# A change to a kernel

A Trainium2 kernel in raw Bass. Each change is traced through the code before it is run; then its result is given, and at the end why.

## The inputs

The reference program's inputs, by name, type and shape:

~~~text
x: float32 [4, 256, 256]
fside_BxSxS_0: float32 [4, 256, 256]
cond_512: float32 [4, 64]
L0_cond_w: float32 [256]
L0_cond_u: float32 [256]
L0_attn_Wq: float32 [2048, 256]
L0_attn_bq: float32 [2048]
L0_attn_Wk: float32 [512, 256]
L0_attn_bk: float32 [512]
L0_attn_Wv: float32 [512, 256]
L0_attn_bv: float32 [512]
L0_attn_Wo: float32 [256, 2048]
L0_attn_bo: float32 [256]
L0_attn_key_weights: float32 [32]
L0_cond2_w: float32 [256]
L0_cond2_u: float32 [256]
L0_ffn_gate_w: float32 [8, 256]
L0_ffn_w_gate: float32 [8, 256, 176]
L0_ffn_w_up: float32 [8, 256, 176]
L0_ffn_w_down: float32 [8, 176, 256]
L0_ffn_shgate_w: float32 [256]
L0_ffn_shw_gate: float32 [256, 352]
L0_ffn_shw_up: float32 [256, 352]
L0_ffn_shw_down: float32 [352, 256]
L1_cond_w: float32 [256]
L1_cond_u: float32 [256]
L1_attn_w1: float32 [320, 256]
L1_attn_b1: float32 [320]
L1_attn_conv_w: float32 [320, 320, 4]
L1_attn_conv_b: float32 [320]
L1_attn_wa: float32 [320, 320]
L1_attn_ba: float32 [320]
L1_attn_wx: float32 [320, 320]
L1_attn_bx: float32 [320]
L1_attn_lam: float32 [320]
L1_attn_w2: float32 [256, 320]
L1_attn_b2: float32 [256]
L1_cond2_w: float32 [256]
L1_cond2_u: float32 [256]
L1_ffn_wg: float32 [256, 8]
L1_ffn_fc1_w: float32 [8, 256, 1024]
L1_ffn_fc1_b: float32 [8, 1024]
L1_ffn_fc2_w: float32 [8, 1024, 256]
L1_ffn_fc2_b: float32 [8, 256]
L2_cond_w: float32 [256]
L2_cond_u: float32 [256]
L2_attn_Wq: float32 [256, 2048]
L2_attn_Wk: float32 [256, 2048]
L2_attn_Wv: float32 [256, 2048]
L2_attn_Wo: float32 [2048, 256]
L2_attn_bo: float32 [256]
L2_cond2_w: float32 [256]
L2_cond2_u: float32 [256]
L2_ffn_weight: float32 [256, 256]
L2_ffn_scale_weight: float32 [256]
L2_ffn_bias: float32 [256]
L3_cond_w: float32 [256]
L3_cond_u: float32 [256]
L3_attn_time_decay: float32 [256]
L3_attn_time_first: float32 [256]
L3_attn_time_mix_k: float32 [1, 1, 256]
L3_attn_time_mix_v: float32 [1, 1, 256]
L3_attn_time_mix_r: float32 [1, 1, 256]
L3_attn_Wk: float32 [256, 256]
L3_attn_Wv: float32 [256, 256]
L3_attn_Wr: float32 [256, 256]
L3_attn_Wo: float32 [256, 256]
L3_cond2_w: float32 [256]
L3_cond2_u: float32 [256]
L3_ffn_gate_w: float32 [8, 256]
L3_ffn_w_gate: float32 [8, 256, 176]
L3_ffn_w_up: float32 [8, 256, 176]
L3_ffn_w_down: float32 [8, 176, 256]
L3_ffn_sw_gate: float32 [256, 704]
L3_ffn_sw_up: float32 [256, 704]
L3_ffn_sw_down: float32 [704, 256]
L3_ffn_shared_gate_w: float32 [256, 1]
~~~

## The kernel

This version passes the check below. Parts that the changes do not touch are left out, as marked.

~~~python
from contextlib import ExitStack
import numpy as np
import concourse.bass as bass
from concourse import mybir
P = 128
NB, T, C = 4, 256, 256
NT = NB * T
CH = C // P
HALF = NT // 2
NL = 8
NP = CH * NB
HALF_FIRST = (0, 1, 4, 5, 2, 3, 6, 7)
# ... lines 13 to 15 left out
NE, EH = 8, 176
L0_SH, L3_SH = 352, 704
R1, TAPS = 320, 4
FF, CAP = 1024, 256
# ... lines 20 to 40 left out
class Steps:
    def __init__(self, eng, sem):
        self.eng, self.sem, self.base, self.n = eng, sem, 0, 0
    def mark(self, ins):
        self.n += 1
        return ins.then_inc(self.sem, 1)
    def wait(self):
        self.eng.wait_ge(self.sem, self.base + self.n)
    def link(self, ins):
        self.mark(ins)
        self.wait()
# ... lines 52 to 57 left out
def build_program(nc, io):
    outer = ExitStack()
    def sem(name):
        return outer.enter_context(nc.semaphore(name))
    def keep(name, shape, dt=F32):
        return outer.enter_context(nc.sbuf_tensor(name, shape, dt))
    xT = keep("xT", [P, CH, NT])
    xin = keep("xin", [P, CH, NT])
# ... lines 66 to 70 left out
    gain = keep("gain", [P, NB])
    mod = keep("mod", [P, 3, CH, NT])
# ... lines 73 to 77 left out
    terms = keep("terms", [P, 2, 2, T])
    sums = keep("sums", [P, 2, 2, T])
# ... lines 80 to 82 left out
    uk_ready = sem("uk_ready")
    euk_ready = sem("euk_ready")
# ... lines 85 to 96 left out
    dstep, astep, pstep = steps["dve"], steps["act"], steps["pool"]
# ... lines 98 to 102 left out
    def part(x, i):
        return x[:, :, :].rearrange("p c t -> p (c t)")[:, ds(i * T, T)]
    def turn_of(l, i):
        if l < 2:
            return NP * l + HALF_FIRST.index(i)
        group = next(g for g in TOGETHER if l in g)
        return NP * group[0] + len(group) * i + l - group[0]
    def piece_scan(dve, l, i, k, step):
        if step == 0:
            dve.tensor_scalar(uk[:, k, :], part(fside, i), vec("u", NP * l + i), 30.0, ALU.add, ALU.min).then_inc(uk_ready, 1)
            return
        dec = decay[:, ds(NP * l + i, 1)]
        kind, src = ((0, ekv), (1, ek))[(step - 1) // 2]
        if step % 2:
            dve.tensor_tensor_scan(scans[:, k, kind, 0, :], dec.to_broadcast([P, T]), part(src, i), 0.0, ALU.mult, ALU.add)
            return
        ins = dve.tensor_tensor_scan(scans[:, k, kind, 1, 0:T - 1][:, ::-1], part(src, i)[:, 1:T][:, ::-1],
# ... lines 120 to 123 left out
        for step in range(5):
            piece_scan(dve, l, i, k, step)
    def piece_act(act, l, i, k):
        act.wait_ge(uk_ready, turn_of(l, i) + 1)
        act.activation(terms[:, k, 1, :], uk[:, k, :], ACT.Exp).then_inc(euk_ready, 1)
    def piece_sum(pool, l, i, k, step):
        if step == 0:
            pool.wait_ge(euk_ready, turn_of(l, i) + 1)
            pool.wait_ge(scans_ready, turn_of(l, i) + 1)
            pstep.mark(pool.tensor_tensor(sums[:, k, :, :], scans[:, k, :, 0, :], scans[:, k, :, 1, :], ALU.add))
        elif step == 1:
            pstep.mark(pool.tensor_tensor(terms[:, k, 0, :], terms[:, k, 1, :], part(fside, i), ALU.mult))
        else:
            pstep.wait()
            pool.tensor_tensor(sums[:, k, :, :], sums[:, k, :, :], terms[:, k, :, :], ALU.add).then_inc(sums_ready, 1)
    def piece_pool(pool, l, i, k):
        for step in range(3):
            piece_sum(pool, l, i, k, step)
    PIECE_POOL_STEPS = 2
    def piece_quotient(dve, l, i, k, step):
# ... lines 144 to 161 stand in the diff
        pool.tensor_tensor(terms[:, k, 0, :], terms[:, k, 1, :], part(fside, i), ALU.mult).then_inc(bonus_ready, 1)
    def first_total(pe, p, total):
        k = p % 2
        pe.wait_ge(scans_ready, p + 1)
        pe.matmul(total, ident[:, :], scans[:, k, :, 0, :], start=True, stop=False)
        pe.matmul(total, ident[:, :], scans[:, k, :, 1, :], start=False, stop=False)
        pe.wait_ge(bonus_ready, p + 1)
        pe.matmul(total, ident[:, :], terms[:, k, :, :], start=False, stop=True).then_inc(sums_ready, 1)
    def first_scans(dve, p):
        for step in range(1, 5):
            piece_scan(dve, 0, HALF_FIRST[p], p % 2, step)
    def first_quotient(dve, p, total):
        i, k = HALF_FIRST[p], p % 2
        den = sums[:, k, 1, :]
        dve.wait_ge(sums_ready, p + 1)
        dstep.mark(dve.tensor_scalar(den, total[:, T:2 * T], 1e-8, None, ALU.max))
        if p + 2 < NP:
            piece_scan(dve, 0, HALF_FIRST[p + 2], k, 0)
        dstep.wait()
        dstep.link(dve.reciprocal(den, den))
        dstep.mark(dve.tensor_tensor(part(mod[:, 0], i), total[:, 0:T], den, ALU.mult))
    def block_dve(dve, l):
        for i in range(NP):
# ... lines 185 to 187 left out
        piece_finish(dve, l, NP - 1, (NP - 1) % 2)
    def block_act(act, l):
        for i in range(NP):
            piece_act(act, l, i, i % 2)
    def block_pool(pool, l):
        for i in range(NP):
# ... lines 194 to 203 left out
    def condition_half(dve, l, sig, h):
        dve.wait_ge(sig_ready, 2 * l + h + 1)
        for b in (2 * h, 2 * h + 1):
            c = slice(b * T, (b + 1) * T)
            ins = dve.scalar_tensor_tensor(out=xin[:, :, c], in0=sig[:, :, c], scalar=gain[:, b:b + 1],
                                           in1=mod[:, l % 3, :, c], op0=ALU.mult, op1=ALU.mult)
        ins.then_inc(xin_ready, 1)
    def quarter(x, n):
        return x[:, n % 2, n // 2 * HALF:(n // 2 + 1) * HALF]
    def quarter_act(act, l, n):
        act.activation(quarter(xin, n), quarter(xT, n), ACT.Sigmoid).then_inc(sig_ready, 1)
    def added_act(act, l, n):
        act.wait_ge(x_added, ADDED[l - 1] + n + 1)
        quarter_act(act, l, n)
    def quarter_dve(dve, l, n):
# ... lines 219 to 225 stand in the diff
    chosen_dram = nc.dram_tensor("chosen_out_scratch", (2 * NT, C), F32, kind="Internal").ap()
    chosen_zeroed = sem("chosen_zeroed")
    l0_weights = ExitStack()
    wkvq = l0_weights.enter_context(nc.sbuf_tensor("wkvq", [P, 512 + 1024], F32))
    ps_s = l0_weights.enter_context(nc.psum_tensor("ps_s", [P, 2, 1024], F32))
    totals = [ps_s[:, k, 0:HALF] for k in range(2)]
    w_early, w_late = sem("w_kv_q0_q1"), sem("w_q2_q3")
    EARLY = 1024
    FIRST_PIECES = 5
    def stage_first():
        with ExitStack() as st:
# ... lines 237 to 274 left out
            def _(act):
# ... lines 276 to 278 left out
                astep.link(act.activation(wexp[:, 0, :], vecs[:, 0:2 * NL], ACT.Exp))
                act.activation(wexp[:, 1, :], wexp[:, 0, :], ACT.Exp, scale=-1.0).then_inc(s_wexp, 1)
                def bound_exp(h):
                    act.wait_ge(s_fmin, h + 1)
                    act.activation(parts(ek)[h], parts(fmin)[h], ACT.Exp).then_inc(s_ek, 1)
                bound_exp(0)
                bound_exp(1)
                for p in range(FIRST_PIECES):
                    if p == 2:
                        bound_exp(2)
                    if p == FIRST_PIECES - 1:
                        act.wait_ge(s_x, 16)
                        condition_act(act, xin)
                    piece_act(act, 0, HALF_FIRST[p], p % 2)
            @block.vector
            def _(dve):
# ... lines 295 to 333 left out
                dstep.wait()
                condition_half(dve, 0, xin, 0)
    stage_first()
    def stage_l0_attn(l):
# ... lines 338 to 341 left out
        with ExitStack() as st:
            def sb(name, shape, dt=F32):
                return st.enter_context(nc.sbuf_tensor(name, shape, dt))
# ... lines 345 to 409 left out
            def next_piece(p):
                return l + 1, HALF_FIRST[p], p % 2
# ... lines 412 to 513 left out
            def _(act):
                def evac(n, what):
# ... lines 516 to 590 left out
            def _(dve):
                def rope_first(h, what, step):
# ... lines 593 to 606 left out
                    else:
                        dstep.wait()
                        out = kr[:, 0, 2 * h:2 * h + 2, :].rearrange("p b t -> p (b t)") if k else qr[:, 0, columns]
                        dve.tensor_tensor(out, a, b, ALU.add).then_inc(s["rope_done"], 1)
                def rope_sin(n, what):
# ... lines 612 to 618 left out
                    dstep.mark(dve.tensor_tensor(heads(t2[:, :], NB), heads(swapped, NB), sinb, ALU.mult))
                def rope_add(n, what):
                    dstep.wait()
# ... lines 622 to 632 left out
                def max_rows(g):
                    dve.wait_ge(s["s_ready"], g + 1)
                    for i in range(4):
                        view, m = scores(g)[i // 2][:, i % 2, :], mask[:, 0:T] if i < 2 else mask[:, P:T]
                        ins = dve.tensor_tensor_reduce(out=view, in0=view, in1=m, scale=-1.0, scalar=-NEG, op0=ALU.add,
# ... lines 638 to 652 left out
                for p in range(FIRST_PIECES, NP):
# ... lines 654 to 658 left out
                first_quotient(dve, NP - 1, totals[(NP - 1) % 2])
                dstep.wait()
# ... lines 661 to 665 left out
                for c in range(L0_PAIRS):
                    for u in range(NU):
# ... lines 668 to 689 left out
                            rope_add(c + 1, 0)
                        if c < LAST and u == 13:
                            rope_sin(c + 1, "k")
                        if c < LAST and u == 14:
                            rope_add(c + 1, "k")
                        if u in (0, 3) and c:
                            for step in (0, 1, 2) if u == 0 else (3, 4):
# ... lines 697 to 705 stand in the diff
                        if u == 15:
                            piece_finish(dve, *next_piece(2 * c))
                        if c == LAST and u in (12, 13):
                            for step in (0, 1, 2) if u == 12 else (3, 4):
                                piece_scan(dve, *next_piece(NP - 1), step)
                recip(ALL - 1)
                piece_finish(dve, *next_piece(NP - 1))
# ... lines 713 to 717 left out
            def _(pe):
                def item(n, what):
# ... lines 720 to 732 left out
                    if what[0] == "v":
                        for t in range(NB):
                            for k in range(CH):
                                ins = pe.matmul(ps[:, t * P:(t + 1) * P],
                                                xin[:, k, h * HALF + t * P:h * HALF + t * P + P], wv[:, k, :],
                                                start=(k == 0), stop=(k == CH - 1))
                    else:
                        w = wk if what[0] == "k" else wq[:, int(what[1])]
                        for k in range(CH):
                            ins = pe.matmul(ps[:, :], w[:, k, :], xin[:, k, h * HALF:(h + 1) * HALF],
# ... lines 743 to 751 left out
                def score(g):
# ... lines 753 to 756 left out
                    elif b == 0:
# ... lines 758 to 851 left out
    def route_act(act, lt, n):
        act.wait_ge(sub_ready, n)
        act.activation(lt[:, 1, :, :], lt[:, 1, :, :], ACT.Exp).then_inc(exp_ready, 1)
    def route_dve(dve, lt, one, rank, n):
        bc = lambda v: v.unsqueeze(2).to_broadcast([P, 8, NE])
        dstep.link(dve.tensor_reduce(one[:, 2, :], lt[:, 0, :, :], AX_X, ALU.max))
        dve.tensor_tensor(lt[:, 1, :, :], lt[:, 0, :, :], bc(one[:, 2, :]), ALU.subtract).then_inc(sub_ready, 1)
# ... lines 859 to 876 left out
    def stage_moe(l, name):
        NE_CH = EH * NE // P
        NCH = NE_CH + -(-(L0_SH if name == "L0" else L3_SH) // P)
        more = l + 1 < NL
        with ExitStack() as st:
            def sb(n, shape, dt=F32):
                return st.enter_context(nc.sbuf_tensor(name + n, shape, dt))
# ... lines 884 to 895 left out
            rowsb = sig
            act_g = sb("actg", [P, 2, HALF])
            hid = sb("hid", [P, NCH, NT])
            ps_y = st.enter_context(nc.psum_tensor(name + "ps_y", [P, CH, 2, HALF], F32))
# ... lines 900 to 903 left out
            def after(eng, n, count):
                if count > 0:
                    eng.wait_ge(s[n], moe_left[n] + count)
# ... lines 907 to 909 left out
            def _(sp):
# ... lines 911 to 925 left out
                else:
                    for n in range(4):
                        sp.wait_ge(x_added, ADDED[l] + n + 1)
                        sp.dma_start(quarter(io["yT"], n), quarter(xT, n)).then_inc(stored, 16)
                    sp.wait_ge(stored, 64)
            @block.gpsimd
            def _(pool):
                def weigh(ch, which):
                    after(pool, "prod_ready", 2 * ch + 2)
                    pool.tensor_tensor(hid[:, ch, :], hid[:, ch, :], rowsb[:, which, :], ALU.mult).then_inc(s["hid_ready"], 1)
                for ch in range(NCH):
                    if more and ch % 2 == 0:
                        piece_pool(pool, l + 1, ch // 2, ch // 2 % 2)
                    if not more:
                        if ch == 0:
                            after(pool, "rows_ready", 1)
                        weigh(ch, 0 if ch < NE_CH else 1)
                if more:
                    piece_pool(pool, l + 1, NP - 1, (NP - 1) % 2)
            @block.scalar
            def _(act):
                def gu_split(ch):
                    after(act, f"gu{ch % 2}", 16 * (ch // 2) + 16)
                    after(act, "gu_done", 2 * ch - 2)
                    act.activation(wgu_hi[:, ch % 2, :], wgu[:, ch % 2, :], ACT.Identity).then_inc(s["gu_hi"], 1)
                def dn_split(ch):
                    k = ch % 2
                    after(act, f"dn{k}", 16 * (ch // 2) + 16)
                    after(act, "hid_ready", ch + 1)
                    after(act, "down_done", ch - 1)
                    if ch == 1:
                        after(act, "gu_done", 2 * NCH)
                    act.activation(wdn_hi[:, k, :], wdn[:, k, :], ACT.Identity)
                    for h in range(2):
                        half = slice(h * HALF, (h + 1) * HALF)
                        act.activation(hid_hi[:, k, half], hid[:, ch, half], ACT.Identity).then_inc(s["dn_hi"], 1)
                quarter_act(act, l, 3)
                for h in range(2):
                    act.wait_ge(xin_ready, 2 * l + 1 + h)
                    act.activation(half_of(xin_hi, h), half_of(xin, h), ACT.Identity).then_inc(s["x_hi"], 1)
                gu_split(0)
                route_act(act, lt, l // 6 * 2 + 1)
                after(act, "router_done", 1)
                logits = ps_y[:, 0, 0, 0:8 * (NE + 1)].rearrange("p (t e) -> p t e", t=8)
                act.activation(wide[:, 1, :, :], logits[:, :, NE:NE + 1].to_broadcast([P, 8, P]),
                               ACT.Sigmoid).then_inc(s["shared_ready"], 1)
                for ch in range(NCH):
                    for h in range(2):
                        if h == 0 and ch + 1 < NCH:
                            gu_split(ch + 1)
                        after(act, "gu_done", 2 * ch + h + 1)
                        after(act, "prod_ready", 2 * ch + h - 1)
                        act.activation(act_g[:, h, :], ps_g[:, h, :], ACT.Silu).then_inc(s["silu_done"], 1)
                        if more and ch % 2 == 0 and h == 0:
                            piece_act(act, l + 1, ch // 2, ch // 2 % 2)
                        if (ch, h) == (1, 1):
                            after(act, "rows_done", 1)
                            for j in range(2):
                                ins = act.activation(rowsb[:, j, :], ps_y[:, j, :, :].rearrange("p a t -> p (a t)"),
                                                     ACT.Identity)
                            ins.then_inc(s["rows_ready"], 1)
                for ch in range(1, NCH):
                    dn_split(ch)
                    if more and ch == 2:
                        piece_act(act, l + 1, NP - 1, (NP - 1) % 2)
                if more:
# ... lines 992 to 995 left out
            def _(dve):
                def gu_split(ch):
                    k = ch % 2
                    after(dve, "gu_hi", ch + 1)
                    dve.tensor_tensor(wgu_lo[:, k, :], wgu[:, k, :], wgu_hi[:, k, :], ALU.subtract).then_inc(s["gu_lo"], 1)
                def dn_split(ch):
                    k = ch % 2
                    for h in range(2):
                        half = slice(h * HALF, (h + 1) * HALF)
                        after(dve, "dn_hi", 2 * ch + h - 1)
                        if h == 0:
                            dve.tensor_tensor(wdn_lo[:, k, :], wdn[:, k, :], wdn_hi[:, k, :], ALU.subtract)
                        dve.tensor_tensor(hid_lo[:, k, half], hid[:, ch, half], hid_hi[:, k, half],
                                          ALU.subtract).then_inc(s["dn_lo"], 1)
# ... lines 1010 to 1017 stand in the diff
                            piece_scan(dve, l + 1, i, i % 2, step)
                def quotient_steps(i, steps):
                    if more and i >= 0:
                        for step in steps:
                            piece_quotient(dve, l + 1, i, i % 2, step)
                quarter_dve(dve, l, 2)
                quarter_dve(dve, l, 3)
                for h in range(2):
                    after(dve, "x_hi", h + 1)
                    dve.tensor_tensor(half_of(xin_lo, h), half_of(xin, h), half_of(xin_hi, h),
                                      ALU.subtract).then_inc(s["x_lo"], 1)
                gu_split(0)
                after(dve, "router_done", 1)
                after(dve, "ld_gate", 32)
                logits = ps_y[:, 0, 0, 0:8 * (NE + 1)].rearrange("p (t e) -> p t e", t=8)
# ... lines 1033 to 1045 left out
                for ch in range(NCH):
                    i = ch // 2
                    for h in range(2):
                        if h == 0 and ch + 1 < NCH:
                            gu_split(ch + 1)
                        after(dve, "silu_done", 2 * ch + h + 1)
                        dve.tensor_tensor(hid[:, ch, h * HALF:(h + 1) * HALF], act_g[:, h, :], ps_u[:, h, :],
                                          ALU.mult).then_inc(s["prod_ready"], 1)
                        if more and h == 1 and ch >= 2:
                            weigh(ch - 2)
                        if i < NP - 1:
# ... lines 1057 to 1086 stand in the diff
                    dve.tensor_tensor(x, x, ps_y[:, n % 2, n // 2, :], ALU.add).then_inc(x_added, 1)
                    if more and n >= 2:
                        quarter_dve(dve, l + 1, n - 2)
            @block.tensor
            def _(pe):
                unread_products(pe, ps_y[:, 1, 1, :], 4)
                after(pe, "ld_gate", 32)
                pe.wait_ge(xin_ready, 2 * l + 2)
                for t in range(8):
                    for k in range(CH):
                        ins = pe.matmul(ps_y[:, 0, 0, t * (NE + 1):(t + 1) * (NE + 1)], xin[:, k, t * P:(t + 1) * P],
                                        wgate[:, k, :], start=(k == 0), stop=(k == CH - 1))
                ins.then_inc(s["router_done"], 1)
                def gate_up(ch):
                    k = ch % 2
                    after(pe, "gu_lo", ch + 1)
                    for h in range(2):
                        after(pe, "prod_ready", 2 * ch + h - 1)
                        if ch == 0:
                            after(pe, "x_lo", h + 1)
# ... lines 1107 to 1112 left out
                def rows():
                    after(pe, "comb_ready", 1)
                    after(pe, "shared_ready", 1)
                    for j in range(2):
                        for t in range(8):
                            ins = pe.transpose(ps_y[:, j, t // 4, t % 4 * P:t % 4 * P + P], wide[:, j, t, :], ident[:, :])
                    ins.then_inc(s["rows_done"], 1)
                def down(ch):
                    k = ch % 2
                    if ch == 0:
                        after(pe, "rows_ready", 1)
# ... lines 1124 to 1130 stand in the diff
                        for m in range(CH):
                            for j, (w, x) in enumerate(terms):
                                ins = pe.matmul(ps_y[:, m, h, :], w[:, k, m * P:(m + 1) * P], x[:, h * HALF:(h + 1) * HALF],
                                                start=(ch == 0), stop=(ch == NCH - 1 and j == 2))
                            if ch == NCH - 1:
                                ins.then_inc(s["down_done"], 1)
                    if ch < NCH - 1:
                        ins.then_inc(s["down_done"], 1)
                for ch in range(NCH):
                    gate_up(ch)
                    if ch == 1:
                        rows()
                for ch in range(NCH):
                    if ch == 1:
                        after(pe, "silu_done", 2 * NCH)
                        unread_products(pe, ps_g[:, 0, :], 2)
                    down(ch)
                if more:
                    unread_products(pe, ps_g[:, 0, :], 2)
            left = {n: 1 for n in ("router_done", "shared_ready", "comb_ready", "rows_done", "rows_ready")}
            left.update(ld_gate=32, gu_done=2 * NCH, silu_done=2 * NCH, prod_ready=2 * NCH, hid_ready=NCH, down_done=NCH + 3)
            left.update(x_hi=2, x_lo=2, gu_hi=NCH, gu_lo=NCH, dn_hi=2 * NCH - 2, dn_lo=2 * NCH - 2)
            for k in range(2):
                left[f"gu{k}"] = left[f"dn{k}"] = 16 * len(range(k, NCH, 2))
            for n in moe_left:
                moe_left[n] += left[n]
    def stage_l1_attn(l):
        TP = T + 6
        RC = 3
        rows = (P, P, R1 - 2 * P)
        with ExitStack() as st:
            def sb(n, shape, dt=F32):
                return st.enter_context(nc.sbuf_tensor("R_" + n, shape, dt))
# ... lines 1164 to 1166 left out
            hid = sb("hid", [P, CH, NB, TP])
# ... lines 1168 to 1175 left out
            names = ("ld_conv ld_gate ld_w2 zeroed done evac lam_ln "
# ... lines 1177 to 1191 left out
            def _(pool):
                pstep.mark(pool.memset(zeros[:, :], 0.0))
                pool.memset(hid[:, :, :, :], 0.0)
# ... lines 1195 to 1199 left out
            def _(act):
                quarter_act(act, l, 3)
                astep.link(act.activation(lam[:, 0, :], vecs[:, VEC["lam"][0]:VEC["lam"][0] + RC], ACT.Abs))
                astep.link(act.activation(lam[:, 1, :], lam[:, 0, :], ACT.Exp, scale=-1.0))
                act.activation(lam[:, 2, :], lam[:, 1, :], ACT.Ln, bias=1.0).then_inc(s["lam_ln"], 1)
                act.wait_ge(s["zeroed"], 1)
                pair = lambda x: x.rearrange("p (b t) -> p b t", b=2)
                def first(h):
                    for f in range(RC):
                        g = 3 * h + f
                        act.wait_ge(s["done"], g + 1)
                        if f < 2:
                            ins = act.activation(hid[:, f, 2 * h:2 * h + 2, 3:3 + T], pair(ps[:, g, :]), ACT.Silu, bias=vec("b1", f))
                        else:
                            act.activation(hid2[0:64, 2 * h:2 * h + 2, 3:3 + T], pair(ps[0:64, g, :]), ACT.Silu,
# ... lines 1215 to 1217 left out
                        ins.then_inc(s["evac"], 1)
                def convolved(h, f):
                    g, n = G_CONV[h] + f, rows[f]
                    act.wait_ge(s["done"], g + 1)
                    act.activation(conv[0:n, f, h512(h)], ps[0:n, g % 8, :], ACT.Identity,
                                   bias=vec("convb", f)[0:n, :]).then_inc(s["evac"], 1)
                def gates(h, j):
                    dst, b = ((rec, "ba"), (inp, "bx"))[j]
                    for f in range(RC):
                        g, n = G_GATE[h] + RC * j + f, rows[f]
                        act.wait_ge(s["done"], g + 1)
                        act.activation(dst[0:n, f, h512(h)], ps[0:n, g % 8, :], ACT.Sigmoid,
                                       bias=vec(b, f)[0:n, :]).then_inc(s["evac"], 1)
                def powers(h):
                    act.wait_ge(s["lam_ready"], 1)
                    act.wait_ge(s["evac"], G_GATE[h] + RC)
# ... lines 1234 to 1247 left out
                def next_piece(i):
                    piece_act(act, l + 1, i, i % 2)
# ... lines 1250 to 1274 left out
            def _(dve):
# ... lines 1276 to 1284 left out
                for h in range(2):
# ... lines 1286 to 1290 left out
                    dve.wait_ge(s["evac"], G_GATE[h] + 2 * RC)
# ... lines 1292 to 1313 left out
            def _(pe):
                group = [0]
                def product(pairs, n):
                    g = group[0]
                    group[0] += 1
                    if g >= 8:
                        pe.wait_ge(s["evac"], g - 7)
# ... lines 1321 to 1329 left out
                for h in range(2):
                    pe.wait_ge(s["evac"], 3 * (h + 1))
# ... lines 1332 to 1338 left out
                    pe.wait_ge(s["evac"], G_CONV[h] + RC)
# ... lines 1340 to 1344 left out
                for h in range(2):
                    for m in range(CH):
                        if m == 0:
                            pe.wait_ge(s["evac"], G_OUT + 2 * h + m - 7)
# ... lines 1349 to 1356 left out
                pe.wait_ge(s["evac"], G_OUT - 3)
                unread_products(pe, ps[:, (G_OUT + 4) % 8, :], 2)
    def stage_l1_ffn(l):
        HC = FF // P
        with ExitStack() as st:
            def sb(n, shape, dt=F32):
                return st.enter_context(nc.sbuf_tensor("E_" + n, shape, dt))
# ... lines 1364 to 1372 left out
            before = sb("before", [P, NE * 16])
# ... lines 1374 to 1384 left out
            rows = sb("rows", [P, 16, C])
            dT = sb("dT", [P, CH, SLOTS])
            hid = sb("hid", [P, 2, HC, CAP])
# ... lines 1388 to 1398 left out
            def _(sp):
# ... lines 1400 to 1416 left out
                for q in range(4):
                    for choice_k in range(2):
                        first = choice_k * NT + 2 * q * P
# ... lines 1420 to 1423 left out
            def _(pool):
                pool.wait_ge(s["tok_stored"], 16)
                pool.wait_ge(s["token_ready"], 1)
                for i in range(16):
                    pool.indirect_dma_start(out=rows[:, i, :], out_offset=None, in_=tok_dram,
                                            in_offset=bass.IndirectOffsetOnAxis(ap=tokeni[:, i:i + 1], axis=0),
                                            bounds_check=NT - 1, oob_is_err=False) \
                        .then_inc(s["rows0a" if i < 2 else f"rows{i // 4}"], 16)
# ... lines 1432 to 1446 left out
            def _(act):
# ... lines 1448 to 1455 left out
                def turned(n, first, last):
                    act.wait_ge(s["rows_turned"], n + 1)
                    bank = first % HALF
                    act.activation(dT[:, 0, first:last], ps[:, 6, bank:bank + last - first], ACT.Identity).then_inc(s["dT_act"], 1)
# ... lines 1460 to 1487 left out
            def _(dve):
# ... lines 1489 to 1495 left out
                dve.tensor_tensor_scan(before[:, :], seq[:, 2, :], hot[:, :], 0.0, ALU.mult, ALU.add).then_inc(s["before_ready"], 1)
# ... lines 1497 to 1534 left out
                def turned(n, first, last):
                    dve.wait_ge(s["rows_turned"], n + 1)
                    bank = first % HALF
                    dve.tensor_copy(dT[:, 1, first:last], ps[:, 7, bank:bank + last - first]).then_inc(s["dT_dve"], 1)
# ... lines 1539 to 1577 left out
            def _(pe):
# ... lines 1579 to 1643 left out
                for e in range(NE):
# ... lines 1645 to 1648 left out
                    if e % 2 and e // 2 + 1 < 4:
                        g = e // 2 + 1
                        pe.wait_ge(s[f"rows{g}"], 64)
# ... lines 1652 to 1664 left out
    def stage_l2_attn(l):
# ... lines 1666 to 1668 left out
        with ExitStack() as st:
            def sb(n, shape, dt=F32):
                return st.enter_context(nc.sbuf_tensor("K_" + n, shape, dt))
# ... lines 1672 to 1687 left out
            ps_y = st.enter_context(nc.psum_tensor("K_ps_y", [P, HALF], F32))
# ... lines 1689 to 1714 left out
            def _(pool):
                pstep.mark(pool.memset(kv[:, :, :, :], 0.0))
                pool.memset(vs[:, :, :, :, HD:HS], 1.0).then_inc(s["zeroed"], 1)
                def split(p, k, n):
                    pool.wait_ge(s["w_hi"], p + 1)
                    pool.tensor_tensor(wqkv_lo[:, k, :, :], wqkv[:, k, :, :], wqkv_hi[:, k, :, :],
                                       ALU.subtract).then_inc(s["w_lo"], 1)
                def split_wo(p, k):
                    pool.wait_ge(s["wo_hi"], p + 1)
                    pool.tensor_tensor(wo_lo[:, k, :], wo[:, k, :], wo_hi[:, k, :], ALU.subtract).then_inc(s["wo_lo"], 1)
# ... lines 1725 to 1734 left out
            def _(act):
# ... lines 1736 to 1745 left out
                for h in range(2):
                    act.wait_ge(xin_ready, 2 * l + 1 + h)
                    act.activation(half_of(xin_hi, h), half_of(xin, h), ACT.Identity).then_inc(s["x_hi"], 1)
# ... lines 1749 to 1758 left out
                def step(n, j, i):
# ... lines 1760 to 1763 left out
                    act.activation(qT[:, j % 2, :], ps_q[:, :], ACT.Relu).then_inc(s["q_evac"], 1)
# ... lines 1765 to 1794 left out
            def _(dve):
                def turned(n, k):
                    dve.wait_ge(s["t_evac"], n + 1)
                    dve.tensor_tensor(oT_lo[:, k, :], ps_t[:, :], oT_hi[:, k, :], ALU.subtract).then_inc(s["t_low"], 1)
# ... lines 1799 to 1802 left out
                for h in range(2):
                    dve.wait_ge(s["x_hi"], h + 1)
                    dve.tensor_tensor(half_of(xin_lo, h), half_of(xin, h), half_of(xin_hi, h),
                                      ALU.subtract).then_inc(s["x_lo"], 1)
# ... lines 1807 to 1945 left out
    def stage_l2_ffn(l):
        with ExitStack() as st:
# ... lines 1948 to 1953 left out
            def _(pool):
                piece_pool(pool, l + 2, NP - 1, 1)
            @block.scalar
            def _(act):
                quarter_act(act, l, 3)
                for g in range(4):
                    act.wait_ge(s["done"], g + 1)
                    act.activation(scaled[:, g, :], ps[:, g, :], ACT.Identity, scale=vec("fscale", g % 2),
# ... lines 1962 to 1967 left out
            def _(dve):
                quarter_dve(dve, l, 2)
                quarter_dve(dve, l, 3)
                piece_finish(dve, l + 1, NP - 1, 0)
                for g in range(4):
                    dve.wait_ge(s["scaled"], g + 1)
                    x = quarter(xT, g)
                    dve.tensor_tensor(x, x, scaled[:, g, :], ALU.add).then_inc(x_added, 1)
                    if g == 0:
                        piece_finish(dve, l + 2, NP - 1, 1)
# ... lines 1978 to 1980 left out
            def _(pe):
                pe.wait_ge(ld_fw, 16)
                for g in range(4):
# ... lines 1984 to 1986 left out
                    for k in range(CH):
                        ins = pe.matmul(ps[:, g, :], fw[:, k, m * P:(m + 1) * P], xin[:, k, half(g // 2)],
# ... lines 1989 to 1991 left out
    def stage_l3_attn(l):
        LOW = -1.0e38
        with ExitStack() as st:
            def sb(n, shape, dt=F32):
                return st.enter_context(nc.sbuf_tensor("V_" + n, shape, dt))
# ... lines 1997 to 2001 left out
            top = sb("top", [P, CH, NB, T + 1])
            num = sb("num", [P, CH, NB, T + 1])
            den = sb("den", [P, CH, NB, T + 1])
            grow = sb("grow", [P, CH, NT])
            ps = st.enter_context(nc.psum_tensor("V_ps", [P, 8, HALF], F32))
            keep1, keep2 = sb("keep1", [P, CH, NT]), sb("keep2", [P, CH, NT])
            out1, out2 = sb("out1", [P, CH, NT]), sig
            names = "ld_w w_exp scaled mixed done evac diff_ready exp_ready num_ready top_ready rwkv_ready".split()
            s = {n: sem("V_" + n) for n in names}
            block = st.enter_context(nc.Block())
            half = lambda h: slice(h * HALF, (h + 1) * HALF)
            wave = lambda x: x.rearrange("p (b t) -> p b t", b=NB)
            @block.sync
            def _(sp):
# ... lines 2016 to 2022 stand in the diff
                    b = slice(first, first + n)
# ... lines 2024 to 2029 stand in the diff
            def _(act):
                quarter_act(act, l, 3)
                act.wait_ge(xin_ready, 2 * l + 2)
                for j, n in enumerate(("mk", "mv", "mr")):
                    for ch in range(CH):
                        act.activation(mixed[:, j, ch, :], xin[:, ch, :], ACT.Identity, scale=vec(n, ch)).then_inc(s["scaled"], 1)
                act.activation(rest[:, 6:8], vecs[:, VEC["decay"][0]:VEC["decay"][0] + 2], ACT.Exp).then_inc(s["w_exp"], 1)
                def evac(g):
                    dst, ch, h = (k, v, r)[g // 4], g // 2 % 2, g % 2
                    act.wait_ge(s["done"], g + 1)
                    act.activation(dst[:, ch, half(h)], ps[:, g % 8, :], ACT.Sigmoid if g >= 8 else ACT.Identity) \
                        .then_inc(s["evac"], 1)
                for g in range(8):
                    evac(g)
# ... lines 2044 to 2051 stand in the diff
                for n in range(3):
                    added_act(act, l + 1, n)
            @block.vector
            def _(dve):
                quarter_dve(dve, l, 2)
                quarter_dve(dve, l, 3)
                dve.memset(top[:, :, :, 0:1], LOW)
                dve.memset(num[:, :, :, 0:1], 0.0)
                dve.memset(den[:, :, :, 0:1], 0.0)
                dstep.link(dve.tensor_scalar(rest[:, 0:6], vecs[:, VEC["mk"][0]:VEC["mk"][0] + 6], -1.0, 1.0, ALU.mult, ALU.add))
                for j in range(3):
                    for ch in range(CH):
                        dve.wait_ge(s["scaled"], 2 * j + ch + 1)
                        m = wave(mixed[:, j, ch, :])[:, :, 1:T]
                        ins = dve.scalar_tensor_tensor(out=m, in0=wave(xin[:, ch, :])[:, :, 0:T - 1],
                                                       scalar=rest[:, 2 * j + ch:2 * j + ch + 1], in1=m, op0=ALU.mult, op1=ALU.add)
                    ins.then_inc(s["mixed"], 1)
                dve.wait_ge(s["w_exp"], 1)
                dstep.link(dve.tensor_scalar(rest[:, 6:8], rest[:, 6:8], -1.0, None, ALU.mult))
                for ch in range(CH):
                    dve.wait_ge(s["evac"], 2 * ch + 2)
                    decayed, first, kc = rest[:, 6 + ch:7 + ch], vec("first", ch), wave(k[:, ch, :])
                    for b in range(NB):
# ... lines 2075 to 2088 stand in the diff
                    dstep.link(dve.tensor_tensor(grow[:, ch, :], keep2[:, ch, :], v[:, ch, :], ALU.mult))
                    for b in range(NB):
                        c = slice(b * T, (b + 1) * T)
                        dve.tensor_tensor_scan(num[:, ch, b, 1:T + 1], keep1[:, ch, c], grow[:, ch, c], 0.0, ALU.mult, ALU.add)
                    for b in range(NB):
                        c = slice(b * T, (b + 1) * T)
                        ins = dve.tensor_tensor_scan(den[:, ch, b, 1:T + 1], keep1[:, ch, c], keep2[:, ch, c], 0.0,
                                                     ALU.mult, ALU.add)
                    dstep.mark(ins)
                    dve.wait_ge(s["exp_ready"], 2 * ch + 2)
                    dstep.link(dve.tensor_tensor(k[:, ch, :], out2[:, ch, :], v[:, ch, :], ALU.mult))
                    d, e1, e2 = den[:, ch, :, 0:T], wave(out1[:, ch, :]), wave(out2[:, ch, :])
# ... lines 2101 to 2103 left out
                    for part_of in ((slice(0, NT),) if ch == 0 else (half(0), half(1))):
                        dstep.link(dve.reciprocal(out2[:, ch, part_of], out2[:, ch, part_of]))
                        dve.wait_ge(s["top_ready"], ch + 1 + (part_of.start > 0))
                        dve.tensor_tensor(r[:, ch, part_of], r[:, ch, part_of], out2[:, ch, part_of],
                                          ALU.mult).then_inc(s["rwkv_ready"], 1)
                for g in range(4):
                    dve.wait_ge(s["done"], 12 + g + 1)
                    x = quarter(xT, g)
# ... lines 2112 to 2115 left out
            def _(pe):
                unread_products(pe, ps[:, 7, :], 7)
                pe.wait_ge(s["ld_w"], 16)
                for g in range(16):
# ... lines 2120 to 2122 left out
                    else:
                        m, h = h, m
                        if g == 12:
                            pe.wait_ge(s["evac"], 8)
# ... lines 2127 to 2131 left out
                    if g >= 8:
                        pe.wait_ge(s["evac"], g - 7)
# ... lines 2134 to 2243 left out
~~~

## The check

Each version is built for the chip and then run in the instruction-level simulator with its race detector on. The run must end, and the outputs must be finite and agree with the reference within bounds. A version can fail by a data race, a semaphore race, a deadlock, NaN or inf, wrong values, a read of memory that it has not written, or a refusal by the build. The simulator fills memory that was never written with NaN and refuses most reads of bytes that still belong to an earlier tile.

## Change 1, to the kernel above

~~~diff
--- before.py
+++ after.py
@@ -144,18 +144,14 @@
         den = sums[:, k, 1, :]
         if step == 0:
             dve.wait_ge(sums_ready, turn_of(l, i) + 1)
-            dstep.mark(dve.tensor_scalar(den, den, 1e-8, None, ALU.max))
-        elif step == 1:
-            dstep.wait()
             dstep.mark(dve.reciprocal(den, den))
         else:
             dstep.wait()
-            dstep.mark(dve.scalar_tensor_tensor(out=part(mod[:, l % 3], i), in0=sums[:, k, 0, :], scalar=gain[:, i % NB:i % NB + 1],
-                                                in1=den, op0=ALU.mult, op1=ALU.mult))
+            dstep.mark(dve.scalar_tensor_tensor(out=part(mod[:, l % 3], i), in0=den, scalar=1e8, in1=sums[:, k, 0, :],
+                                                op0=ALU.min, op1=ALU.mult))
     def piece_finish(dve, l, i, k):
-        for step in range(3):
+        for step in range(2):
             piece_quotient(dve, l, i, k, step)
-    PIECE_DVE_STEPS = 3
     def first_bonus(pool, p):
         i, k = HALF_FIRST[p], p % 2
         pool.wait_ge(euk_ready, p + 1)
@@ -219,7 +215,10 @@
         if n == 0:
             dstep.wait()
         dve.wait_ge(sig_ready, 4 * l - 1 + n)
-        ins = dve.tensor_tensor(quarter(xin, n), quarter(xin, n), quarter(mod[:, l % 3], n), ALU.mult)
+        for b in (n // 2 * 2, n // 2 * 2 + 1):
+            x = xin[:, n % 2, b * T:(b + 1) * T]
+            ins = dve.scalar_tensor_tensor(out=x, in0=x, scalar=gain[:, b:b + 1], in1=mod[:, l % 3, n % 2, b * T:(b + 1) * T],
+                                           op0=ALU.mult, op1=ALU.mult)
         if n % 2:
             ins.then_inc(xin_ready, 1)
     tok_dram = nc.dram_tensor("token_scratch", (NT, C), F32, kind="Internal").ap()
@@ -697,9 +696,8 @@
                                 piece_scan(dve, *next_piece(2 * c - 1), step)
                         if u == 7 and c:
                             piece_quotient(dve, *next_piece(2 * c - 1), 0)
+                        if u == 8 and c:
                             piece_quotient(dve, *next_piece(2 * c - 1), 1)
-                        if u == 8 and c:
-                            piece_quotient(dve, *next_piece(2 * c - 1), 2)
                         if u in (4, 8, 10, 11):
                             for step in {4: (0,), 8: (1, 2), 10: (3,), 11: (4,)}[u]:
                                 piece_scan(dve, *next_piece(2 * c), step)
@@ -1010,8 +1008,12 @@
                 def weigh(ch):
                     after(dve, "rows_ready", 1)
                     after(dve, "prod_ready", 2 * ch + 2)
-                    dve.tensor_tensor(hid[:, ch, :], hid[:, ch, :], rowsb[:, 0 if ch < NE_CH else 1, :],
-                                      ALU.mult).then_inc(s["hid_ready"], 1)
+                    which = 0 if ch < NE_CH else 1
+                    if ch < NCH - 2:
+                        rows = ps_y[:, which, :, :].rearrange("p a t -> p (a t)")
+                    else:
+                        rows = rowsb[:, which, :]
+                    dve.tensor_tensor(hid[:, ch, :], hid[:, ch, :], rows, ALU.mult).then_inc(s["hid_ready"], 1)
                 def scan_steps(i, steps):
                     if more:
                         for step in steps:
@@ -1057,30 +1059,29 @@
                             if ch % 2 == 0:
                                 scan_steps(i, ((1, 2), (3, 4))[h])
                             elif h == 0 and i < NP - 2:
-                                quotient_steps(i - 1, (0,))
                                 scan_steps(i + 1, (0,))
                             elif h == 1 and i < NP - 2:
-                                quotient_steps(i - 1, (1, 2))
+                                quotient_steps(i - 1, (0, 1))
                 if more:
                     weigh(NCH - 2)
                     weigh(NCH - 1)
                 for ch in range(1, NCH):
                     dn_split(ch)
                     if ch == 2:
-                        quotient_steps(NP - 3, (0, 1, 2))
+                        quotient_steps(NP - 3, (0, 1))
                         scan_steps(NP - 1, (0,))
                     if ch == 3:
                         scan_steps(NP - 1, (1, 2))
                     if ch == 4:
                         scan_steps(NP - 1, (3, 4))
                     if ch == 5:
-                        quotient_steps(NP - 2, (0, 1))
+                        quotient_steps(NP - 2, (0,))
                     if ch == 6:
-                        quotient_steps(NP - 2, (2,))
+                        quotient_steps(NP - 2, (1,))
                     if ch == 8:
-                        quotient_steps(NP - 1, (0, 1))
+                        quotient_steps(NP - 1, (0,))
                     if ch == 9:
-                        quotient_steps(NP - 1, (2,))
+                        quotient_steps(NP - 1, (1,))
                 for n in range(4):
                     after(dve, "down_done", NCH + n)
                     x = quarter(xT, n)
@@ -1124,7 +1125,7 @@
                     terms = ((wdn_hi, hid_hi[:, k, :]), (wdn_hi, hid_lo[:, k, :]), (wdn_lo, hid_hi[:, k, :]))
                     if ch == 0:
                         after(pe, "dn0", 16)
-                        after(pe, "hid_ready", 1)
+                        after(pe, "hid_ready", NCH - 2 if more else 1)
                         terms = ((wdn, hid[:, 0, :]),)
                     for h in range(2):
                         after(pe, "dn_lo", 2 * ch + h - 1 if ch else 0)
@@ -2016,7 +2017,6 @@
                 sp.dma_start(w[:, :, :, :], io["l3_w"]).then_inc(s["ld_w"], 16)
             @block.gpsimd
             def _(pool):
-                pool.wait_ge(s["evac"], 12)
                 for ch, first, n in ((0, 0, NB), (1, 0, NB // 2), (1, NB // 2, NB // 2)):
                     if first == 0:
                         pool.wait_ge(s["num_ready"], ch + 1)
@@ -2024,6 +2024,8 @@
                     x = num[:, ch, b, 0:T]
                     pstep.link(pool.tensor_tensor(x, x, wave(out1[:, ch, :])[:, b, :], ALU.mult))
                     pstep.link(pool.tensor_tensor(x, x, wave(k[:, ch, :])[:, b, :], ALU.add))
+                    if ch == 0:
+                        pool.wait_ge(s["evac"], 12)
                     rb = wave(r[:, ch, :])[:, b, :]
                     pool.tensor_tensor(rb, rb, x, ALU.mult).then_inc(s["top_ready"], 1)
             @block.scalar
@@ -2044,8 +2046,11 @@
                 for ch in range(CH):
                     for j, pair in enumerate(((keep1, keep2), (out1, out2))):
                         act.wait_ge(s["diff_ready"], 2 * ch + j + 1)
+                        diff, other = pair if j == 0 else pair[::-1]
+                        act.activation(other[:, ch, :], diff[:, ch, :], ACT.Relu)
+                        astep.link(act.activation(diff[:, ch, :], diff[:, ch, :], ACT.Relu, scale=-1.0))
                         for x in pair:
-                            ins = act.activation(x[:, ch, :], x[:, ch, :], ACT.Exp)
+                            ins = act.activation(x[:, ch, :], x[:, ch, :], ACT.Exp, scale=-1.0)
                         ins.then_inc(s["exp_ready"], 1)
                 for g in range(8, 12):
                     evac(g)
@@ -2075,14 +2080,10 @@
                         ins = dve.tensor_tensor_scan(top[:, ch, b, 1:T + 1], decayed.to_broadcast([P, T]),
                                                      k[:, ch, b * T:(b + 1) * T], LOW, ALU.add, ALU.max)
                     dstep.link(ins)
-                    before, after = top[:, ch, :, 0:T], top[:, ch, :, 1:T + 1]
-                    dve.scalar_tensor_tensor(out=wave(keep1[:, ch, :]), in0=before, scalar=decayed, in1=after,
-                                             op0=ALU.add, op1=ALU.subtract)
-                    dve.tensor_tensor(wave(keep2[:, ch, :]), kc, after, ALU.subtract).then_inc(s["diff_ready"], 1)
-                    dstep.link(dve.scalar_tensor_tensor(out=wave(out2[:, ch, :]), in0=kc, scalar=first, in1=before,
-                                                        op0=ALU.add, op1=ALU.max))
-                    dstep.link(dve.tensor_tensor(wave(out1[:, ch, :]), before, wave(out2[:, ch, :]), ALU.subtract))
-                    dve.scalar_tensor_tensor(out=wave(out2[:, ch, :]), in0=kc, scalar=first, in1=wave(out2[:, ch, :]),
+                    before = top[:, ch, :, 0:T]
+                    dve.scalar_tensor_tensor(out=wave(keep1[:, ch, :]), in0=before, scalar=decayed, in1=kc,
+                                             op0=ALU.add, op1=ALU.subtract).then_inc(s["diff_ready"], 1)
+                    dve.scalar_tensor_tensor(out=wave(out2[:, ch, :]), in0=kc, scalar=first, in1=before,
                                              op0=ALU.add, op1=ALU.subtract).then_inc(s["diff_ready"], 1)
                 for ch in range(CH):
                     dve.wait_ge(s["exp_ready"], 2 * ch + 1)
~~~

### Trace

1. Hunks in order.
- `piece_quotient`: the max step is dropped. Step 0 is a reciprocal in place on `sums[:, k, 1, :]`; step 1 is min with 1e8 times `sums[:, k, 0, :]` into `mod`, without `gain`. `piece_finish` has two steps and `PIECE_DVE_STEPS` is gone.
- `quarter_dve`: one multiply becomes two with `gain[:, b:b+1]`.
- L0 attention: quotient steps at u 7 and 8 are renumbered.
- MoE `weigh`: reads `ps_y` directly for `ch < NCH - 2`.
- MoE loop: `quotient_steps(i - 1, ...)` moves wholly to `h == 1`; `scan_steps(i + 1, (0,))` stays at `h == 0`. The tail is renumbered.
- MoE `down(0)`: waits `hid_ready` NCH - 2 if `more`.
- L3 pool: the `evac` 12 wait moves inside the loop.
- L3 act: two Relu activations per pair, then Exp with scale -1.
- L3 dve: only the two raw differences are written.

2. Quotient arithmetic. The old result was num * gain / max(den, 1e-8). The new one is min(1/den, 1e8) * num, with gain applied in `quarter_dve`. For den of at least 1e-8 these agree. Could gain be applied twice or never? Layer 0 goes through `first_quotient`, which has no gain, and `condition_half`, which has it. Later layers go through `quarter_dve`, which now has it. For quarter n, b is n//2*2 and the next: n = 0 gives b 0 and 1, and n = 3 gives 2 and 3, channel n % 2 = 1. Old part i used `gain[:, i % NB]`, the same b. The step 1 read of `den` follows `dstep.wait()` after the marked reciprocal. Whether a left-out line names `PIECE_DVE_STEPS` cannot be seen. This closes on the printed lines.

3. L0 attention. u = 7 takes step 0 and u = 8 takes step 1, then `piece_scan` steps 1 and 2 of piece 2c. The order against `sums_ready` is kept: piece 2c's step 0 at u = 4 follows `piece_finish` of piece 2c-2 at u = 15 of the previous pair. Closed.

4. `weigh`. With P = 128, NE_CH = 8*176/128 = 11 and L0 has NCH = 11 + 3 = 14. The one PSUM input `ps_y[:, which]` is [P, 1024] after the rearrange and `hid` is in SBUF, so VectorE has at most one PSUM tensor input, as the Trainium skill's PSUM page allows. Can `down(0)` overwrite the rows early? The loop weighs ch - 2 for ch = 2..13, which is chunks 0..11, 12 increments; `down(0)` waits for 14 - 2 = 12. Chunks 12 and 13 use `rowsb`. Does ACT's copy collide on the bank? `after(dve, "rows_ready", 1)` follows that copy. Can it deadlock? All `gate_up` calls precede `down(0)` on PE, and `weigh` itself waits only for `rows_ready` and `prod_ready`. Closed.

5. The MoE loop move: what did the old order protect? `piece_scan(..., step 0)` writes `uk[:, k, :]` and increments `uk_ready`. ACT then runs `act.activation(terms[:, k, 1, :], uk[:, k, :], ACT.Exp)`. Piece i+1 shares slot k with piece i-1. Pool reads `terms[:, k, 1, :]` of piece i-1 in step 1, and `terms[:, k, :, :]` in step 2, whose add increments `sums_ready`. The only printed wait on `sums_ready` for these pieces is step 0 of `piece_quotient`. Formerly DVE waited for `sums_ready` of i-1 and then issued step 0 of i+1, so `uk_ready` carried Pool's reads to ACT. Now `uk_ready` of i+1 is raised at ch = 2i+1, h = 0, while the `sums_ready` wait is at h = 1.

6. First trip with a shared slot: i = 1, pieces 0 and 2, k = 0. At ch = 3, h = 0, DVE does `gu_split(4)`, waits `silu_done` 7, writes the product (`prod_ready` 7), then issues step 0 of piece 2. At ch = 3, h = 1 it makes `prod_ready` 8, does `weigh(1)`, and only then waits for piece 0's sums.
Is the `uk` overwrite ordered? ACT's Exp of piece 0 stands before the Silu of (0, 1), and DVE has waited for `silu_done` 7. The skill calls ACT strict FIFO, so the `uk` side closes.

7. The `terms` side: does another wait order ACT's Exp of piece 2 after Pool's step 2 of piece 0? ACT issues it at ch = 4, h = 0. Its waits before that are:
- `gu_split(5)`: the gu DMA and `gu_done` 8.
- `gu_done` 9: PE's `gate_up(4)`, h = 0, which itself waits `gu_lo` 5 and `prod_ready` 7.
- `prod_ready` 2*4+0-1 = 7.
- `uk_ready` for piece 2.
`gu_lo` 5 comes from `gu_split(4)` at the start of DVE's ch = 3, `prod_ready` 7 from ch = 3, h = 0, and `uk_ready` just after it. All precede DVE's wait for `sums_ready` of piece 0. The first DVE increments after that wait that could inform ACT are `gu_lo` 6 and `prod_ready` 9, at ch = 4. ACT does not need them before this Exp.

8. Can Pool reach ACT another way? With `more`, Pool's body is only `piece_pool`; its increments are `pstep` and `sums_ready`. `hid_ready` comes from DVE here. The SP lines are partly left out, but the gu load for chunk 5 would need to wait on Pool's sums to help, and nothing printed suggests it. The write of `terms[:, 0, 1, :]` by ACT and its read by Pool therefore have no order.

9. Middle trip i = 3: ACT's Exp of piece 4 at ch = 8 waits `prod_ready` 15 (ch 7, h 0); piece 2's quotient wait is at ch 7, h 1. Same gap. Last, i = 5: piece 6 against piece 4, same gap. In the tail at ch == 2, quotient NP-3 = 5 precedes scan step 0 of piece 7, so that pair stays ordered.

10. Are `scans` and `sums` also exposed? Steps 1 to 4 of piece i+1 run at ch = 2i+2, after the quotient of i-1. Pool's rewrite of `sums` waits `scans_ready` from those scans. Closed: only `terms` is open.

11. L3 arithmetic. With D = before + decay - k, the old values are exp(min(D, 0)) and exp(-max(D, 0)). The new code writes Relu(D) to `keep2` and Relu(-D) to `keep1`, then Exp with scale -1: the same values. With D = k + first - before, `pair[::-1]` makes `out2` the difference, giving out2 = exp(min(D, 0)) and out1 = exp(-max(D, 0)), again as before. LOW = -1e38 keeps D finite. `astep.link` completes both Relus before the Exps read them.

12. L3 Pool. `r` is first read after `pool.wait_ge(s["evac"], 12)` inside the loop at ch 0. `out1` and `k` are behind `num_ready`, whose increment is in left-out lines, while DVE waits `exp_ready` 2ch + 2 and links the write of `k` before them. No fault is shown.

13. Weighing. The arithmetic and PSUM changes hold. The MoE reordering removed the sole chain from Pool's reads of `terms` to ACT's next write of the same slot. In practice Pool may finish well earlier, so values would likely stay right, but the missing order exists on every schedule. The forecast is a data race on `terms` in the L0 MoE stage.

Verdict before the run: it fails with a data race (chance of passing: 7 in 100).

### Result

The version failed with a data race.

~~~text
RaceCondition: Single-core race (core 0)
WRITE(terms) without proper synchronization with prior op READ(terms) which is Pool instruction #186, but this WRITE is only synchronized with Pool instructions through #184.
Prior Instruction I-3832 :  PL TensorTensor out=[dt.float32@terms_set:[[1024, 128], [1, 256]]] in=[dt.float32@terms_set+256:[[1024, 128], [1, 256]], dt.float32@fside_set:[[2048, 128], [1, 256]]] op=AluOpType.mult  update:S[pool_steps]++1
Current Instruction I-3937 : ACT Activation wait:S[uk_ready]>=19 out=[dt.float32@terms_set+256:[[1024, 128], [1, 256]]] in=[dt.float32@uk_set:[[512, 128], [1, 256]], 0, 1, 0] func=ActivationFunctionType.Exp  update:S[euk_ready]++1
~~~

## Trying a fix

Steps 5 to 8 found this. Pool #186 is step 1 of piece 0, reading `terms[:, 0, 1, :]`; ACT's wait `uk_ready` 19 is layer 2, piece 2 (16 + 2 + 1). Restoring quotient step 0 ahead of `scan_steps(i + 1, (0,))` also covers step 9's trips.

~~~diff
--- before.py
+++ after.py
@@ -1060,7 +1060,8 @@
                                 scan_steps(i, ((1, 2), (3, 4))[h])
                             elif h == 0 and i < NP - 2:
+                                quotient_steps(i - 1, (0,))
                                 scan_steps(i + 1, (0,))
                             elif h == 1 and i < NP - 2:
-                                quotient_steps(i - 1, (0, 1))
+                                quotient_steps(i - 1, (1,))
                 if more:
                     weigh(NCH - 2)
~~~

DVE again waits for piece i-1's `sums_ready` before it raises `uk_ready` for piece i+1, so Pool's reads reach ACT's Exp. The reciprocal runs at `h == 0` and the product at `h == 1`, behind `dstep.wait()`. No semaphore count changes, and the order is the passing kernel's, so no new deadlock is expected. The remaining risk is a second fault in the L3 or PSUM hunks that this race hid. Chance of passing: 85 in 100.

The patched version passed the check.

The run confirms that the restored order passes the check; the patched version was not run on a chip. The patch cures the fault, giving up only the grouping of both quotient steps at `h == 1`. Issuing `scan_steps(i + 1, (0,))` there after the quotient is an untried alternative. The try's "layer 2, piece 2" rests on `TOGETHER`, which is not printed: it is likely, not shown. The race itself does not rest on it, since the message shows Pool's read and ACT's write of the same bytes at `terms_set+256`. No run tested another hunk alone.

## Why change 1 failed

The deciding rule is in the Trainium skill's overview: engines run in parallel and are ordered only by semaphores. Before the change, `quotient_steps(i - 1, (0,))` ahead of `scan_steps(i + 1, (0,))` protected these lines. Pool's final add raises `sums_ready` after `pstep.wait()`, so that wait covers step 1's read too. A chip has the same gap; whether its timing opens the gap is not run.

The trace in hindsight. The forecast of the trace was right. Steps 5 to 7 decided it, and they hold: the lost wait, then the recount of ACT's other waits. The result settles step 8's doubt for the reported pair: the left-out SP loads give ACT no route past Pool's read. Step 2 rested on unseen uses of `PIECE_DVE_STEPS`; the build went through. Step 12 rested on left-out `num_ready` lines, and a passing run does not prove that hunk by itself. The patched version keeps the arithmetic, `weigh` and L3 changes and passed with them together. Step 9's later pairs are not named by the message; the same added line covers them.

To carry over. When a step that contains a semaphore wait is moved later, list each signal now issued before it. For every engine that such a signal releases, check whether it reads or overwrites memory that the awaited work uses, and whether another wait still orders the two, not only the moved instruction's own operands.
